# Overlap of the first group's projection and rotary work with the layer-norm and value prologue, with the buffers, semaphores and Vector order that go with it

A Trainium2 kernel in raw Bass, reviewed for correctness before it was run.

## The reference

~~~python
import numpy as np
import jax
import jax.numpy as jnp
def _softmax(x, axis=-1):
    return jax.nn.softmax(x, axis=axis)
def _gelu(x):
    return jax.nn.gelu(x, approximate=True)
def _silu(x):
    return jax.nn.silu(x)
def _sigmoid(x):
    return jax.nn.sigmoid(x)
def _layernorm(x, axis=-1, eps=1e-05):
    m = jnp.mean(x, axis=axis, keepdims=True)
    v = jnp.var(x, axis=axis, keepdims=True)
    return (x - m) / jnp.sqrt(v + eps)
def _scatter_add(tgt, idx, src, axis=0):
    return tgt.at[idx].add(src)
def _segment_sum(src, seg, n):
    return jax.ops.segment_sum(src, seg, n)
kernel_name = 'mk_seq_preln_d1_jaxref_r8_9b32d2'
def setup_inputs(seed: int=0):
    np.random.seed(seed)
    _w = jnp.asarray
    def _L0_attn_setup():
        import jax, jax.numpy as jnp
        import numpy as np
        B, S, E = (2, 256, 256)
        H, KVH, D = (32, 8, 64)
        ROPE_THETA = 10000.0
        def apply_rope(t, pos):
            d = t.shape[-1]
            half = d // 2
            inv_freq = 1.0 / ROPE_THETA ** (jnp.arange(half, dtype=jnp.float32) / half)
            ang = pos[:, None].astype(jnp.float32) * inv_freq[None, :]
            cos = jnp.cos(ang)[None, None]
            sin = jnp.sin(ang)[None, None]
            t1, t2 = (t[..., :half], t[..., half:])
            return jnp.concatenate([t1 * cos - t2 * sin, t1 * sin + t2 * cos], axis=-1).astype(t.dtype)
        key = jax.random.key(seed)
        ks = jax.random.split(key, 5)
        sc = 1.0 / np.sqrt(E)
        return {'x': jax.random.normal(ks[0], (B, S, E), jnp.float32), 'Wq': jax.random.normal(ks[1], (E, H * D), jnp.float32) * sc, 'Wk': jax.random.normal(ks[2], (E, KVH * D), jnp.float32) * sc, 'Wv': jax.random.normal(ks[3], (E, KVH * D), jnp.float32) * sc, 'Wo': jax.random.normal(ks[4], (H * D, E), jnp.float32) * sc}
    _L0_attn_in = _L0_attn_setup()
    def _L0_ffn_setup():
        import jax, jax.numpy as jnp
        import numpy as np
        EPS = 1e-07
        def per_token_quant_int8(x, eps=EPS):
            absmax = jnp.max(jnp.abs(x), axis=-1, keepdims=True)
            scale = jnp.maximum(absmax, eps) / 127.0
            q = jnp.clip(jnp.round(x / scale), -128, 127).astype(jnp.int8)
            return (q, scale)
        key = jax.random.key(seed)
        k1, k2, k3, k4 = jax.random.split(key, 4)
        B, S, IN, OUT = (4, 512, 256, 256)
        x = jax.random.normal(k1, (B, S, IN), dtype=jnp.float32)
        weight = jax.random.randint(k2, (OUT, IN), -127, 128, dtype=jnp.int32).astype(jnp.int8)
        w_scale = jax.random.uniform(k3, (OUT, 1), dtype=jnp.float32) * 0.01 + 0.0001
        bias = jax.random.normal(k4, (OUT,), dtype=jnp.float32)
        return {'x': x, 'weight': weight, 'w_scale': w_scale, 'bias': bias}
    _L0_ffn_in = _L0_ffn_setup()
    _d = {'L0_attn_x': _L0_attn_in['x'], 'L0_attn_Wq': _L0_attn_in['Wq'], 'L0_attn_Wk': _L0_attn_in['Wk'], 'L0_attn_Wv': _L0_attn_in['Wv'], 'L0_attn_Wo': _L0_attn_in['Wo'], 'L0_ffn_weight': _L0_ffn_in['weight'], 'L0_ffn_w_scale': _L0_ffn_in['w_scale'], 'L0_ffn_bias': _L0_ffn_in['bias']}
    _x0 = _d['L0_attn_x']
    _d['L0_attn_x'] = jax.random.normal(jax.random.fold_in(jax.random.key(seed), 1), (4, 512, 256), dtype=_x0.dtype)
    del _x0
    return _d
def reference(L0_attn_x, L0_attn_Wq, L0_attn_Wk, L0_attn_Wv, L0_attn_Wo, L0_ffn_weight, L0_ffn_w_scale, L0_ffn_bias):
    def _L0_attn_ref(x, Wq, Wk, Wv, Wo):
        import jax, jax.numpy as jnp
        import numpy as np
        B, S, E = (2, 256, 256)
        H, KVH, D = (32, 8, 64)
        ROPE_THETA = 10000.0
        def apply_rope(t, pos):
            d = t.shape[-1]
            half = d // 2
            inv_freq = 1.0 / ROPE_THETA ** (jnp.arange(half, dtype=jnp.float32) / half)
            ang = pos[:, None].astype(jnp.float32) * inv_freq[None, :]
            cos = jnp.cos(ang)[None, None]
            sin = jnp.sin(ang)[None, None]
            t1, t2 = (t[..., :half], t[..., half:])
            return jnp.concatenate([t1 * cos - t2 * sin, t1 * sin + t2 * cos], axis=-1).astype(t.dtype)
        b, s, _ = x.shape
        g = H // KVH
        q = (x @ Wq).reshape(b, s, H, D).transpose(0, 2, 1, 3)
        k = (x @ Wk).reshape(b, s, KVH, D).transpose(0, 2, 1, 3)
        v = (x @ Wv).reshape(b, s, KVH, D).transpose(0, 2, 1, 3)
        pos = jnp.arange(s)
        q = apply_rope(q, pos)
        k = apply_rope(k, pos)
        k = jnp.repeat(k, g, axis=1)
        v = jnp.repeat(v, g, axis=1)
        scores = jnp.einsum('bhqd,bhkd->bhqk', q, k) / jnp.sqrt(jnp.float32(D))
        causal = jnp.tril(jnp.ones((s, s), dtype=bool))
        scores = jnp.where(causal[None, None], scores, jnp.finfo(x.dtype).min)
        attn = jax.nn.softmax(scores, axis=-1)
        out = jnp.einsum('bhqk,bhkd->bhqd', attn, v)
        out = out.transpose(0, 2, 1, 3).reshape(b, s, H * D)
        return out @ Wo
    def _L0_ffn_ref(x, weight, w_scale, bias):
        import jax, jax.numpy as jnp
        import numpy as np
        EPS = 1e-07
        def per_token_quant_int8(x, eps=EPS):
            absmax = jnp.max(jnp.abs(x), axis=-1, keepdims=True)
            scale = jnp.maximum(absmax, eps) / 127.0
            q = jnp.clip(jnp.round(x / scale), -128, 127).astype(jnp.int8)
            return (q, scale)
        q, in_scale = per_token_quant_int8(x)
        acc = jnp.einsum('bsk,nk->bsn', q, weight, preferred_element_type=jnp.int32)
        out = acc.astype(jnp.float32) * in_scale * w_scale[:, 0] + bias
        return out.astype(jnp.float16)
    x = L0_attn_x
    x = x + _L0_attn_ref(_layernorm(x, axis=-1), L0_attn_Wq, L0_attn_Wk, L0_attn_Wv, L0_attn_Wo)
    x = x + _L0_ffn_ref(_layernorm(x, axis=-1), L0_ffn_weight, L0_ffn_w_scale, L0_ffn_bias)
    return x
_drawn_inputs = setup_inputs
def setup_inputs(seed=0):
    import zlib
    import numpy as np
    out = dict(_drawn_inputs(seed))
    spreads = {}
    factors = {}
    for name, (base, spread) in spreads.items():
        noise = np.random.default_rng([zlib.crc32(name.encode()), seed]).standard_normal(out[name].shape)
        drawn = base * np.exp(spread * noise) if base else spread * noise
        out[name] = jnp.asarray(drawn.astype(out[name].dtype))
    for name, factor in factors.items():
        out[name] = (out[name] * factor).astype(out[name].dtype)
    return out
~~~

## The kernel before

This version passed the check below.

Parts that the change does not touch are left out, as marked.

~~~python
import numpy as np
import concourse.bass as bass
from concourse import mybir
from contextlib import ExitStack
BATCH, SEQ, EMB = 4, 512, 256
HEADS, KV_HEADS, HEAD_DIM = 32, 8, 64
GROUP_HEADS = HEADS // KV_HEADS
LN_EPS, QUANT_EPS, QUANT_MAX = 1e-5, 1e-7, 127.0
P = 128
TOK_TILES = BATCH * SEQ // P
Q_TILES = SEQ // P
K_TILES = EMB // P
STEPS = BATCH * KV_HEADS
UNITS = Q_TILES * GROUP_HEADS
PROJ_TILES = 3
KEYS = 2
GROUP_COLS = (GROUP_HEADS + 2) * HEAD_DIM
LAG = 3
ATTEND_LAG = 2
PROJECT_AT = {1: 0, 2: 1, 5: 2}
ROTATE_AT = {4: 0, 5: 1, 8: 2}
HIGH_AT = {6: 0, 8: 1, 10: 2}
MASKED = -3.0e38
PROB_SCALE = 2.0 ** 14
VALUE_SCALE = 2.0 ** 10
EXPONENT_BITS = 0x7F800000
LEAST_SUM = 1e-30
ROUND_MAGIC = 1.5 * 2.0 ** 23
HI, LO = 0, 1
WO_STAGES = 6
WO_CHUNKS = HEADS * HEAD_DIM // (2 * P)
DONE_TILES = TOK_TILES - Q_TILES
FINISH_LAG = 4
LN_STEPS = 5
def attention_ffn_kernel(nc: bass.Bass, x: bass.AP, w_group: bass.AP, w_value: bass.AP, w_out: bass.AP,
# ... lines 36 to 38 left out
    ALU, ACT, AX = mybir.AluOpType, mybir.ActivationFunctionType, mybir.AxisListType
# ... lines 40 to 42 left out
    with ctx:
        def sb(name, shape, dt):
            return ctx.enter_context(nc.sbuf_tensor(name, shape, dt))
        def pb(name):
            return ctx.enter_context(nc.psum_tensor(name, [P, 512], f32))
        def sem(name):
            return ctx.enter_context(nc.semaphore(name))
# ... lines 50 to 62 left out
        wg_raw = [sb(f"wg_raw{n}", [P, K_TILES, GROUP_COLS], f32) for n in range(2)]
        wg = [sb(f"wg{n}", [P, 2, K_TILES, GROUP_COLS], f32r) for n in range(2)]
        vg = [sb(f"vg{n}", [P, 2, Q_TILES, HEAD_DIM], f16) for n in range(2)]
        qT = [sb(f"qT{n}", [P, GROUP_HEADS, SEQ], f32r) for n in range(2)]
        kT = [sb(f"kT{n}", [P, 2, SEQ], f32r) for n in range(2)]
        raw = [sb(f"raw{n}", [P, SEQ], f32)[:, :] for n in range(PROJ_TILES)]
        swp = [sb(f"swp{n}", [P, SEQ], f32)[:, :] for n in range(PROJ_TILES)]
        q_hi, q_lo = [wv[:, HI, j, :] for j in range(KEYS)], [wv[:, LO, j, :] for j in range(KEYS)]
        prob = [sb(f"prob{n}", [P, SEQ], f32) for n in range(4)]
        probT = [sb(f"probT{n}", [P, 2, SEQ], f16) for n in range(4)]
        neg_max = sb("neg_max", [P, 4], f32)
        row_sum = sb("row_sum", [P, UNITS * 2], f32)
        row_inv = sb("row_inv", [P, GROUP_HEADS], f32)
        o_norm = sb("o_norm", [P, GROUP_HEADS * HEAD_DIM], f32)
# ... lines 77 to 99 left out
        xn_all = value[:, 0, :, :].bitcast(f32)
        s_bank = [pb(f"s_bank{n}") for n in range(4)]
        t_bank = [pb(f"t_bank{n}") for n in range(2)]
        o_bank = pb("o_bank")
        x_bank = pb("x_bank")
        const_zeroed, const_ready = sem("const_zeroed"), sem("const_ready")
        x_loaded, wv_loaded = sem("x_loaded"), sem("wv_loaded")
        wo_loaded = [sem(f"wo_loaded{n}") for n in range(WO_STAGES)]
        tables_loaded, ffn_loaded = sem("tables_loaded"), sem("ffn_loaded")
        wg_loaded = [sem(f"wg_loaded{n}") for n in range(2)]
        vg_loaded = [sem(f"vg_loaded{n}") for n in range(2)]
        wv_hi, wv_lo, wo_hi, wo_lo = sem("wv_hi"), sem("wv_lo"), sem("wo_hi"), sem("wo_lo")
        wg_hi, wg_lo = sem("wg_hi"), sem("wg_lo")
        stats_done, aggr_done, ln_step, root_done = sem("stats_done"), sem("aggr_done"), sem("ln_step"), sem("root_done")
        xn_ready, xn_turned, xT_hi, xT_lo = sem("xn_ready"), sem("xn_turned"), sem("xT_hi"), sem("xT_lo")
# ... lines 115 to 130 left out
        LAST = STEPS // 2 - 1
# ... lines 132 to 139 left out
        def following(it, par):
            return (it, 1) if par == 0 else (it + 1, 0)
        def tile_no(it, par, j):
            return it * (2 * PROJ_TILES) + (PROJ_TILES * par + j), j, it * 2 + par
        def unit_no(it, par, u):
# ... lines 145 to 157 left out
        @block.sync
        def _(sp):
            for k in range(K_TILES):
                sp.dma_start(raw[k][:, :], w_value[k * P:(k + 1) * P, :]).then_inc(wv_loaded, 16)
            for b in range(BATCH):
                sp.dma_start(resid[:, b * Q_TILES:(b + 1) * Q_TILES, :],
                             x_tiles[:, b * Q_TILES:(b + 1) * Q_TILES, :]).then_inc(x_loaded, 16)
            sp.dma_start(cos[:, :], cos_table).then_inc(tables_loaded, 16)
            sp.dma_start(sin[:, :], sin_table).then_inc(tables_loaded, 16)
            sp.dma_start(fw_raw[:, :, :], ffn_weight.rearrange("(t p) k -> p t k", p=P)).then_inc(ffn_loaded, 16)
            sp.dma_start(fscale[:, :], ffn_scale.rearrange("n o -> o n").partition_broadcast(P)).then_inc(ffn_loaded, 16)
            sp.dma_start(fbias[:, :], ffn_bias.rearrange("(o n) -> o n", o=1).partition_broadcast(P)).then_inc(ffn_loaded, 16)
            for c in range(WO_CHUNKS):
                if c >= WO_STAGES:
                    sp.wait_ge(wo_lo, c - WO_STAGES + 1)
                sp.dma_start(wo_stage[c % WO_STAGES].rearrange("p (t n) -> p t n", n=EMB),
                             w_out[c * 2 * P:(c + 1) * 2 * P, :].rearrange("(t p) n -> p t n", p=P))\
                    .then_inc(wo_loaded[c % WO_STAGES], 16)
            def swap_halves(it, par, j):
                T, ring, _ = tile_no(it, par, j)
                sp.wait_ge(raw_kept, T + 1)
                for q in range(4):
                    o = q ^ 1
                    sp.dma_start(swp[ring][32 * q:32 * q + 32, :], raw[ring][32 * o:32 * o + 32, :])\
                        .then_inc(swapped[ring], 16)
            def place_queries(it, par, j):
                T, _, _ = tile_no(it, par, j)
                sp.wait_ge(lo_kept, T + 1)
                for a in range(2):
                    h = 2 * j + a
                    rows = slice(64 * a, 64 * a + 64)
                    sp.dma_start(qT[par][0:64, h, :].bitcast(f32), q_hi[j][rows, :].bitcast(f32)).then_inc(q_placed[j], 16)
                    sp.dma_start(qT[par][64:128, h, :].bitcast(f32), q_lo[j][rows, :].bitcast(f32)).then_inc(q_placed[j], 16)
            def projected(it, par):
                for j in range(PROJ_TILES):
                    swap_halves(it, par, j)
                place_queries(it, par, 0)
                place_queries(it, par, 1)
            projected(0, 0)
# ... lines 197 to 200 left out
            for t in range(TOK_TILES):
                sp.wait_ge(out_ready, t + 1)
                sp.dma_start(out_tiles[:, t, :], resid[:, t, :]).then_inc(stored, 16)
            sp.wait_ge(stored, 16 * TOK_TILES)
        @block.gpsimd
        def _(pool):
            def load_group_weights(it, par):
                if not (isinstance(it, int) and it == 0):
                    pool.wait_ge(wg_lo, it * 2 + (par - 1))
                g = (it * 2 + par) % KV_HEADS
                nc.gpsimd.dma_start(wg_raw[par][:, :, :],
                             w_group[bass.ds(g, 1), :, :].rearrange("o (k p) n -> p (o k) n", p=P))\
                    .then_inc(wg_loaded[par], 16)
            def load_values(it, par):
                s = it * 2 + par
                b, g = s // KV_HEADS, s % KV_HEADS
                if isinstance(s, int) and s == 0:
                    pool.wait_ge(v_lo, TOK_TILES)
                if not (isinstance(it, int) and it == 0):
                    pool.wait_ge(pv_done, unit_no(it, par, -UNITS))
                for a in (HI, LO):
                    nc.gpsimd.dma_start(vg[par][:, a, :, :], value[:, a, bass.ds(b * Q_TILES, Q_TILES),
                                                                   bass.ds(g * HEAD_DIM, HEAD_DIM)])\
                        .then_inc(vg_loaded[par], 16)
            for par in range(2):
# ... lines 226 to 230 left out
            nc.gpsimd.memset(zero[:, :], 0.0).then_inc(const_zeroed, 1)
            pool.wait_ge(const_zeroed, 4)
            for m in (ident, ident_b):
                nc.gpsimd.affine_select(out=m[:, :], in_=m[:, :], compare_op=ALU.not_equal, fill=1.0, base=0,
# ... lines 235 to 237 left out
            def split_group_weights(it, par):
                t = it * 2 + par
                pool.wait_ge(wg_loaded[par], it * 16 + 16)
                if not (isinstance(it, int) and it == 0):
                    pool.wait_ge(proj_done, it * 6 + (3 * par - 3))
                nc.gpsimd.tensor_tensor(wg[par][:, HI, :, :], wg_raw[par][:, :, :],
                                        zero[:, :].unsqueeze(2).broadcast_to([P, K_TILES, GROUP_COLS]),
                                        ALU.add).then_inc(wg_hi, 1)
                pool.wait_ge(wg_hi, t + 1)
                nc.gpsimd.tensor_tensor(wg[par][:, LO, :, :], wg_raw[par][:, :, :],
                                        wg[par][:, HI, :, :].bitcast(f32), ALU.subtract).then_inc(wg_lo, 1)
            for par in range(2):
                split_group_weights(0, par)
            def rotate_second(it, par, j):
                T, ring, use = tile_no(it, par, j)
                pool.wait_ge(swapped[ring], use * 64 + 64)
                nc.gpsimd.tensor_tensor(swp[ring][:, :], swp[ring][:, :], sin[:, :], ALU.mult).then_inc(rope_second, 1)
                pool.wait_ge(rope_second, T + 1)
                pool.wait_ge(rope_first, T + 1)
                nc.gpsimd.tensor_tensor(raw[ring][:, :], raw[ring][:, :], swp[ring][:, :], ALU.add).then_inc(rope_done, 1)
            def keep_low(it, par, j):
                T, ring, _ = tile_no(it, par, j)
                pool.wait_ge(hi_kept, T + 1)
                high, low = (kT[par][:, HI, :], kT[par][:, LO, :]) if j == KEYS else (q_hi[j], q_lo[j])
                nc.gpsimd.tensor_tensor(low, raw[ring][:, :], high.bitcast(f32), ALU.subtract).then_inc(lo_kept, 1)
            def rotate_and_split(it, par):
                rotate_second(it, par, 0)
                rotate_second(it, par, 1)
                keep_low(it, par, 0)
                rotate_second(it, par, KEYS)
                keep_low(it, par, 1)
                keep_low(it, par, KEYS)
            pool.wait_ge(tables_loaded, 32)
            rotate_and_split(0, 0)
            load_values(0, 0)
# ... lines 273 to 282 left out
            def scale_columns(t):
                pool.wait_ge(product_scaled, t + 1)
                if t >= 2:
                    pool.wait_ge(biased, t - 1)
                nc.gpsimd.tensor_tensor(scaled[t % 2], row_scaled[t % 2], fscale[:, :], ALU.mult).then_inc(out_scaled, 1)
            def add_residual(t):
                pool.wait_ge(biased, t + 1)
                nc.gpsimd.tensor_tensor(resid[:, t, :], resid[:, t, :], ffn16[t % 2], ALU.add).then_inc(out_ready, 1)
            for t in range(TOK_TILES + 1):
                if t < TOK_TILES:
# ... lines 293 to 296 left out
        def _(pe):
            def turn_xn(t):
# ... lines 299 to 301 left out
                for k in range(K_TILES):
                    last = nc.tensor.transpose(s_bank[t % 4][:, k * P:(k + 1) * P],
                                               xn[t % 2][:, k * P:(k + 1) * P], ident[:, :])
                last.then_inc(xn_turned, 1)
            def split_product(out_ap, left, right, n):
                for k in range(n):
                    for a, b in ((HI, HI), (HI, LO), (LO, HI)):
# ... lines 309 to 312 left out
            def values(t):
                pe.wait_ge(xT_lo, t + 1)
                if t == 0:
                    pe.wait_ge(wv_lo, K_TILES)
                if t >= 2:
                    pe.wait_ge(v_lo, t - 1)
                split_product(t_bank[t % 2][:, :],
                              lambda a, k: xT[:, a, k, t * P:(t + 1) * P],
                              lambda b, k: wv[:, b, k, :], K_TILES).then_inc(v_done, 1)
            pe.wait_ge(const_ready, 4)
            pe.wait_ge(wv_step, K_TILES)
            for k in range(K_TILES):
                last = nc.tensor.matmul(o_bank[:, :], ones[:, :], wv_abs[k][:, :], start=(k == 0), stop=(k == K_TILES - 1))
            last.then_inc(wv_summed, 1)
            pe.wait_ge(wv_step, K_TILES + 2)
            for g in range(KV_HEADS):
                for a in range(2):
# ... lines 330 to 332 left out
            last.then_inc(pow_spread, 1)
            turn_xn(0)
            for t in range(TOK_TILES):
                if t + 1 < TOK_TILES:
                    turn_xn(t + 1)
                values(t)
            pe.wait_ge(fw_cast, 1)
            for n in range(K_TILES):
                for k in range(K_TILES):
                    last = nc.tensor.transpose(o_bank[:, :].bitcast(bf16)[:, k * EMB + n * P:k * EMB + (n + 1) * P],
                                               fw_b[:, n, k * P:(k + 1) * P], ident_b[:, :])
            last.then_inc(fw_turned, 1)
            def project(it, par, j):
                b = (it * 2 + par) // KV_HEADS
                cols = slice(j * P, (j + 1) * P)
                if j == 0:
                    pe.wait_ge(wg_lo, it * 2 + (par + 1))
                split_product(x_bank[:, :],
                              lambda a, k: wg[par][:, a, k, cols],
                              lambda c, k: xT[:, c, k, bass.ds(b * SEQ, SEQ)], K_TILES).then_inc(proj_done, 1)
            def scores(it, par, u):
                i, h = query_tile(u // GROUP_HEADS), u % GROUP_HEADS
                U, n = unit_no(it, par, u), (i + 1) * P
                if not (isinstance(U, int) and U < 4):
                    pe.wait_ge(exp_done, U - 3)
                if u == 0:
                    pe.wait_ge(lo_kept, tile_no(it, par, KEYS)[0] + 1)
                if u in (0, 2):
                    pe.wait_ge(q_placed[h // 2], it * 128 + (64 * par + 64))
                bank, q = s_bank[(par * UNITS + u) % 4], qT[par][:, h, i * P:(i + 1) * P]
                nc.tensor.matmul(bank[:, 0:n], q, kT[par][:, HI, 0:n], start=True, stop=False)
# ... lines 364 to 366 left out
            def turn(it, par, u):
                i, U = query_tile(u // GROUP_HEADS), unit_no(it, par, u)
                pe.wait_ge(exp_done, U + 1)
                if not (isinstance(U, int) and U < 2):
                    if u % 4:
                        pe.wait_ge(probT_lo, U if u % 4 == 3 else U - 1)
                    elif not (isinstance(U, int) and U == 4):
                        pe.wait_ge(oT_lo, part_no(it, par, u // 4) - 1)
# ... lines 375 to 392 left out
            def turn_output(it, par, v):
                at_end = isinstance(it, int) and (it, par, v) == (LAST, 1, Q_TILES - 1)
                pe.wait_ge(probT_lo, unit_no(it, par, UNITS if at_end else 4 * v + 6))
                pe.wait_ge(o_normed, part_no(it, par, v) + 1)
                for a in range(2):
                    last = nc.tensor.transpose(output_bank(v)[:, a * P:(a + 1) * P], o_norm[:, a * P:(a + 1) * P], ident[:, :])
                last.then_inc(o_turned, 1)
            def out_product(it, par, v):
                g, J = (it * 2 + par) % KV_HEADS, part_no(it, par, v)
                pe.wait_ge(oT_lo, J + 1)
                split_product(x_bank[:, 0:EMB],
                              lambda a, k: oT[:, a, k * P:(k + 1) * P],
                              lambda c, k: wo[:, c, g * 2 + k, :], 2).then_inc(wo_done, 1)
            for j in range(PROJ_TILES):
                if j >= 1:
                    pe.wait_ge(raw_kept, j)
                project(0, 0, j)
            pe.wait_ge(xT_lo, TOK_TILES)
            for u in range(LAG):
                scores(0, 0, u)
            def step(it, par, first, last):
                nit, npar = following(it, par)
                T = it * 6 + (3 * par + 3)
                J = part_no(it, par, 0)
                for u in range(UNITS):
# ... lines 418 to 422 left out
                    if u in PROJECT_AT and not last:
                        j = PROJECT_AT[u]
                        if j == 1 or first:
                            pe.wait_ge(raw_kept, T + j)
                        else:
                            pe.wait_ge(resid_added, J - 1 if j == 0 else J)
                        project(nit, npar, j)
                    if u % 4 == 0 and not (first and u < 8):
                        if u in (4, 8) and not last:
                            pe.wait_ge(raw_kept, T + (2 if u == 4 else 3))
                        else:
                            pe.wait_ge(resid_added, J + (u // 4 - 2))
# ... lines 435 to 460 left out
            def ffn_product(t):
# ... lines 462 to 467 left out
                last.then_inc(ffn_done, 1)
            pe.wait_ge(fwT_kept, 1)
            turn_quant(0)
            for t in range(TOK_TILES):
# ... lines 472 to 475 left out
        def _(act):
            for k in range(K_TILES):
                act.wait_ge(wv_step, K_TILES + 4 + k)
                nc.scalar.activation(wv[:, HI, k, :], raw[k][:, :], ACT.Copy).then_inc(wv_hi, 1)
            def keep_value(t):
                act.wait_ge(v_done, t + 1)
                nc.scalar.activation(value[:, HI, t, :], t_bank[t % 2][:, :], ACT.Copy).then_inc(v_hi, 1)
            def scale_wo(c):
                if c == 0:
                    act.wait_ge(pow_kept, 1)
                act.wait_ge(wo_loaded[c % WO_STAGES], 16 * (c // WO_STAGES) + 16)
                nc.scalar.activation(wo[:, HI, 2 * c:2 * c + 2, :].rearrange("p t n -> p (t n)"), wo_stage[c % WO_STAGES],
                                     ACT.Copy, scale=pow_rows[:, c:c + 1]).then_inc(wo_hi, 1)
            def root(n, tiles):
                act.wait_ge(ln_step, n * (LN_STEPS + 1) + 1)
                nc.scalar.activation(root_t[:, tiles], ve[:, tiles], ACT.Sqrt).then_inc(root_done, 1)
            root(0, slice(0, TOK_TILES))
            for t in range(TOK_TILES):
                act.wait_ge(xn_turned, t + 1)
                nc.scalar.activation(xT[:, HI, :, t * P:(t + 1) * P],
                                     s_bank[t % 4][:, 0:EMB].rearrange("p (k n) -> p k n", k=K_TILES),
                                     ACT.Copy).then_inc(xT_hi, 1)
                if t >= 1:
                    keep_value(t - 1)
                if t % 2 == 1:
                    scale_wo(t // 2)
            keep_value(TOK_TILES - 1)
            act.wait_ge(fw_turned, 1)
            nc.scalar.activation(fwT[:, :, :].rearrange("p k n -> p (k n)"), o_bank[:, :].bitcast(bf16)[:, 0:2 * EMB],
                                 ACT.Copy).then_inc(fwT_kept, 1)
            def keep_raw(it, par, j):
                T, ring, _ = tile_no(it, par, j)
                act.wait_ge(proj_done, T + 1)
                if not (isinstance(T, int) and T < PROJ_TILES):
                    act.wait_ge(lo_kept, T - 2)
                nc.scalar.activation(raw[ring][:, :], x_bank[:, :], ACT.Copy,
                                     scale=(1.0 if j == KEYS else HEAD_DIM ** -0.5)).then_inc(raw_kept, 1)
            def keep_high(it, par, j):
                T, ring, _ = tile_no(it, par, j)
                act.wait_ge(rope_done, T + 1)
                if not (isinstance(it, int) and it == 0):
                    act.wait_ge(scores_done, unit_no(it, par, -UNITS))
                if j < KEYS and not (isinstance(T, int) and T < PROJ_TILES):
                    act.wait_ge(q_placed[j], it * 128 + 64 * par)
                dst = kT[par][:, HI, :] if j == KEYS else q_hi[j]
                nc.scalar.activation(dst, raw[ring][:, :], ACT.Copy).then_inc(hi_kept, 1)
            def exponentials(it, par, u):
                U, n = unit_no(it, par, u), (query_tile(u // GROUP_HEADS) + 1) * P
                slot = par * UNITS + u
                act.wait_ge(max_done, U + 1)
                if not (isinstance(U, int) and U < 4):
                    act.wait_ge(turned, U - 3)
                nc.scalar.activation(prob[u % 4][:, 0:n], s_bank[slot % 4][:, 0:n], ACT.Exp,
                                     bias=neg_max[:, slot % 4:slot % 4 + 1],
                                     accum_out=row_sum[:, slot:slot + 1]).then_inc(exp_done, 1)
            def keep_probT(it, par, u):
                U, n = unit_no(it, par, u), (query_tile(u // GROUP_HEADS) + 1) * P
                act.wait_ge(turned, U + 1)
                if not (isinstance(U, int) and U < 4):
                    act.wait_ge(pv_done, U - 3)
                nc.scalar.activation(probT[u % 4][:, HI, 0:n], unit_bank(u)[:, 0:n], ACT.Copy,
                                     scale=PROB_SCALE).then_inc(probT_hi, 1)
            def keep_oT(it, par, v):
                J = part_no(it, par, v)
                act.wait_ge(o_turned, J + 1)
                if not (isinstance(J, int) and J == 0):
                    act.wait_ge(wo_done, J)
                nc.scalar.activation(oT[:, HI, :], output_bank(v)[:, 0:EMB], ACT.Copy).then_inc(oT_hi, 1)
            for j in range(PROJ_TILES):
                keep_raw(0, 0, j)
                if j >= 1:
                    keep_high(0, 0, j - 1)
            keep_high(0, 0, 2)
            act.wait_ge(wo_lo, WO_CHUNKS)
            for u in range(LAG - 1):
                exponentials(0, 0, u)
            def step(it, par, first, last):
                nit, npar = following(it, par)
                for u in range(UNITS):
# ... lines 555 to 568 left out
            def scale_tile(t):
                act.wait_ge(scale_step, 2 * (t // Q_TILES) + 2)
                if t >= 2:
                    act.wait_ge(q_rounded, t - 1)
                nc.scalar.activation(q_real[t % 2], xn_all[:, t, :], ACT.Copy,
                                     scale=in_inv[:, t:t + 1]).then_inc(q_scaled, 1)
            def keep_quant(t):
                act.wait_ge(q_turned, t + 1)
                if t >= 2:
                    act.wait_ge(ffn_done, t - 1)
                nc.scalar.activation(qiT[t % 2].rearrange("p k n -> p (k n)"),
                                     t_bank[t % 2][:, :].bitcast(bf16)[:, 0:EMB], ACT.Copy).then_inc(qT_kept, 1)
            def scale_product(t):
                act.wait_ge(ffn_done, t + 1)
                if t >= 2:
                    act.wait_ge(out_scaled, t - 1)
                nc.scalar.activation(row_scaled[t % 2], s_bank[t % 4][:, 0:EMB], ACT.Copy,
                                     scale=in_scale[:, t:t + 1]).then_inc(product_scaled, 1)
# ... lines 587 to 598 left out
        def _(dve):
            def normaliser(n, tiles):
                nc.vector.tensor_scalar(ve[:, tiles], mean_var[:, tiles, 1], LN_EPS, None, ALU.add).then_inc(ln_step, 1)
                dve.wait_ge(root_done, n + 1)
                at = n * (LN_STEPS + 1) + 1
# ... lines 604 to 609 left out
                ):
                    fn(out_ap[:, tiles]).then_inc(ln_step, 1)
                    at += 1
                    dve.wait_ge(ln_step, at)
            def tile_statistics(t):
                nc.vector.bn_stats(stats[:, t, :], resid[:, t, :]).then_inc(stats_done, 1)
            def aggregate(first_tile, end_tile, done):
                for t in range(first_tile, end_tile):
                    dve.wait_ge(stats_done, done + end_tile)
                    nc.vector.bn_aggr(mean_var[:, t, :], stats[:, t, :]).then_inc(aggr_done, 1)
                dve.wait_ge(aggr_done, done + end_tile)
            dve.wait_ge(wv_loaded, 32)
            for k in range(K_TILES):
                nc.vector.scalar_tensor_tensor(out=wv_abs[k][:, :], in0=raw[k][:, :], scalar=-1.0, in1=raw[k][:, :],
                                               op0=ALU.mult, op1=ALU.max).then_inc(wv_step, 1)
            dve.wait_ge(wv_summed, 1)
            nc.vector.tensor_scalar(wv_pow[:, :], o_bank[:, :], LEAST_SUM, None, ALU.max).then_inc(wv_step, 1)
            dve.wait_ge(wv_step, K_TILES + 1)
            bits = wv_pow[:, :].bitcast(mybir.dt.int32)
            nc.vector.tensor_scalar(bits, bits, EXPONENT_BITS, None, ALU.bitwise_and).then_inc(wv_step, 1)
            dve.wait_ge(wv_step, K_TILES + 2)
            nc.vector.reciprocal(wv_inv[:, :], wv_pow[:, :]).then_inc(wv_step, 1)
            dve.wait_ge(wv_step, K_TILES + 3)
            for k in range(K_TILES):
                nc.vector.scalar_tensor_tensor(out=raw[k][:, :], in0=raw[k][:, :], scalar=VALUE_SCALE, in1=wv_inv[:, :],
                                               op0=ALU.mult, op1=ALU.mult).then_inc(wv_step, 1)
            dve.wait_ge(pow_spread, 1)
            nc.vector.tensor_copy(pow_rows[:, :], x_bank[:, 0:KV_HEADS]).then_inc(pow_kept, 1)
            for t in range(TOK_TILES):
                if t == 0:
                    dve.wait_ge(x_loaded, 16 * BATCH)
                tile_statistics(t)
            aggregate(0, TOK_TILES, 0)
            normaliser(0, slice(0, TOK_TILES))
            def value_low(t):
                dve.wait_ge(v_hi, t + 1)
                nc.vector.tensor_tensor(value[:, LO, t, :], t_bank[t % 2][:, :], value[:, HI, t, :],
                                        ALU.subtract).then_inc(v_lo, 1)
            def wo_low(c):
                dve.wait_ge(wo_hi, c + 1)
                nc.vector.scalar_tensor_tensor(out=wo[:, LO, 2 * c:2 * c + 2, :].rearrange("p t n -> p (t n)"),
                                               in0=wo_stage[c % WO_STAGES], scalar=pow_rows[:, c:c + 1],
                                               in1=wo[:, HI, 2 * c:2 * c + 2, :].rearrange("p t n -> p (t n)").bitcast(f32),
                                               op0=ALU.mult, op1=ALU.subtract).then_inc(wo_lo, 1)
            def normalise(t):
                if t >= 2:
                    dve.wait_ge(xn_turned, t - 1)
                nc.vector.tensor_scalar(xn[t % 2], resid[:, t, :], mean_var[:, t, 0:1], rstd[:, t:t + 1],
                                        ALU.subtract, ALU.mult).then_inc(xn_ready, 1)
            normalise(0)
            normalise(1)
            for k in range(K_TILES):
                dve.wait_ge(wv_hi, k + 1)
                nc.vector.tensor_tensor(wv[:, LO, k, :], raw[k][:, :], wv[:, HI, k, :].bitcast(f32),
                                        ALU.subtract).then_inc(wv_lo, 1)
            for t in range(TOK_TILES):
                dve.wait_ge(xT_hi, t + 1)
                cols = slice(t * P, (t + 1) * P)
                nc.vector.tensor_tensor(xT[:, LO, :, cols],
                                        s_bank[t % 4][:, 0:EMB].rearrange("p (k n) -> p k n", k=K_TILES),
                                        xT[:, HI, :, cols].bitcast(f32), ALU.subtract).then_inc(xT_lo, 1)
                if t + 2 < TOK_TILES:
                    normalise(t + 2)
                if t >= 1:
                    value_low(t - 1)
                if t % 2 == 1:
                    wo_low(t // 2)
            value_low(TOK_TILES - 1)
            dve.wait_ge(ffn_loaded, 48)
            nc.vector.tensor_copy(fw_b[:, :, :], fw_raw[:, :, :].bitcast(mybir.dt.int8)).then_inc(fw_cast, 1)
            dve.wait_ge(tables_loaded, 32)
            def rotate_first(it, par, j):
                T, ring, use = tile_no(it, par, j)
                dve.wait_ge(swapped[ring], use * 64 + 64)
                nc.vector.tensor_tensor(raw[ring][:, :], raw[ring][:, :], cos[:, :], ALU.mult).then_inc(rope_first, 1)
            def keep_probT_low(it, par, u):
                U, n = unit_no(it, par, u), (query_tile(u // GROUP_HEADS) + 1) * P
                dve.wait_ge(probT_hi, U + 1)
                nc.vector.scalar_tensor_tensor(out=probT[u % 4][:, LO, 0:n], in0=unit_bank(u)[:, 0:n], scalar=PROB_SCALE,
                                               in1=probT[u % 4][:, HI, 0:n], op0=ALU.mult, op1=ALU.subtract)\
                    .then_inc(probT_lo, 1)
            def maxima(it, par, u):
# ... lines 692 to 695 left out
            def normalise_output(it, par, v):
                J = part_no(it, par, v)
                at = par * UNITS + v * GROUP_HEADS
                dve.wait_ge(pv_done, J * GROUP_HEADS + GROUP_HEADS)
                if not (isinstance(J, int) and J == 0):
                    dve.wait_ge(o_normed, J)
                nc.vector.reciprocal(row_inv[:, :], row_sum[:, at:at + GROUP_HEADS]).then_inc(inv_done, 1)
                dve.wait_ge(inv_done, J + 1)
                if not (isinstance(J, int) and J == 0):
                    dve.wait_ge(o_turned, J)
                heads = lambda ap: ap.rearrange("p (h d) -> p h d", d=HEAD_DIM)
                nc.vector.scalar_tensor_tensor(out=heads(o_norm[:, :]), in0=heads(o_bank[:, 0:GROUP_HEADS * HEAD_DIM]),
                                               scalar=1.0 / (PROB_SCALE * VALUE_SCALE),
                                               in1=row_inv[:, :].unsqueeze(2).broadcast_to([P, GROUP_HEADS, HEAD_DIM]),
                                               op0=ALU.mult, op1=ALU.mult).then_inc(o_normed, 1)
            def keep_oT_low(it, par, v):
                J = part_no(it, par, v)
# ... lines 713 to 715 left out
            def add_product(it, par, v):
                J = part_no(it, par, v)
                b = (it * 2 + par) // KV_HEADS
                dve.wait_ge(wo_done, J + 1)
                if not (isinstance(J, int) and J == 0):
                    dve.wait_ge(resid_added, J)
                tile = resid[:, bass.ds(b * Q_TILES + query_tile(v), 1), :].rearrange("p o n -> p (o n)")
                nc.vector.tensor_tensor(tile, x_bank[:, 0:EMB], tile, ALU.add).then_inc(resid_added, 1)
            for j in range(PROJ_TILES):
                rotate_first(0, 0, j)
            for u in range(LAG):
                maxima(0, 0, u)
            def step(it, par, first, last):
                nit, npar = following(it, par)
                for u in range(UNITS):
                    if u % 4 == 1 and not (first and u < 8):
# ... lines 732 to 755 left out
            def prepare(b):
                tiles = slice(b * Q_TILES, (b + 1) * Q_TILES)
                for t in range(b * Q_TILES, (b + 1) * Q_TILES):
                    nc.vector.tensor_scalar(xn_all[:, t, :], resid[:, t, :], mean_var[:, t, 0:1], rstd[:, t:t + 1],
                                            ALU.subtract, ALU.mult).then_inc(xn_ready, 1)
                for t in range(b * Q_TILES, (b + 1) * Q_TILES):
                    dve.wait_ge(xn_ready, TOK_TILES + t + 1)
# ... lines 763 to 765 left out
                nc.vector.tensor_scalar(in_scale[:, tiles], in_scale[:, tiles], QUANT_EPS, 1.0 / QUANT_MAX,
                                        ALU.max, ALU.mult).then_inc(scale_step, 1)
                dve.wait_ge(scale_step, 2 * b + 1)
                nc.vector.reciprocal(in_inv[:, tiles], in_scale[:, tiles]).then_inc(scale_step, 1)
            def round_tile(t):
                dve.wait_ge(q_scaled, t + 1)
                nc.vector.tensor_scalar(q_magic[t % 2], q_real[t % 2], QUANT_MAX, ROUND_MAGIC,
                                        ALU.min, ALU.add).then_inc(q_rounded, 1)
            def to_whole(t):
                dve.wait_ge(q_rounded, t + 1)
# ... lines 776 to 779 left out
            def add_bias(t):
                dve.wait_ge(out_scaled, t + 1)
                if t >= 2:
                    dve.wait_ge(out_ready, t - 1)
                nc.vector.tensor_tensor(ffn16[t % 2], scaled[t % 2], fbias[:, :], ALU.add).then_inc(biased, 1)
            prepare(0)
            add_product(LAST, 1, Q_TILES - 1)
# ... lines 787 to 802 left out
_OUTS = [((BATCH, SEQ, EMB), "float32")]
# ... lines 804 to 810 left out
def kernel(**inputs):
# ... lines 812 to 823 left out
    for name, v in ins:
        arrays[f"in_{name}"] = v
        args.append(nc.dram_tensor(f"in_{name}", v.shape, mybir.dt.from_np(v.dtype), kind="ExternalInput").ap())
    for i, (shape, dtype) in enumerate(_OUTS):
        args.append(nc.dram_tensor(f"out_{i}", shape, mybir.dt.from_np(np.dtype(dtype)), kind="ExternalOutput").ap())
# ... lines 829 to 832 left out
~~~

## The change

The first step's query and key projections used to start only after all sixteen token tiles had been normalised, turned and multiplied by the value weights. They need only batch 0, so the change threads `project`, `keep_raw`, `rotate_first` and `keep_high` for step (0, 0) into the token loop at fixed tiles. Because `wv` is still being read then, the first step's query halves go to the idle `qT[1]`. The input load also gets one semaphore per batch, the statistics run while the value weights are being summed, and the reciprocal of a power of two becomes exponent arithmetic.

~~~diff
--- before.py
+++ after.py
@@ -19,8 +19,12 @@
 ATTEND_LAG = 2
 PROJECT_AT = {1: 0, 2: 1, 5: 2}
 ROTATE_AT = {4: 0, 5: 1, 8: 2}
 HIGH_AT = {6: 0, 8: 1, 10: 2}
+PROJECT_FIRST = {4: 0, 6: 1, 8: 2}
+RAW_FIRST = {5: 0, 7: 1, 9: 2}
+ROTATE_FIRST = {8: 0, 9: 1, 11: 2}
+HIGH_FIRST = {10: 0, 12: 1, 14: 2}
 MASKED = -3.0e38
 PROB_SCALE = 2.0 ** 14
 VALUE_SCALE = 2.0 ** 10
 EXPONENT_BITS = 0x7F800000
@@ -66,9 +70,12 @@
         qT = [sb(f"qT{n}", [P, GROUP_HEADS, SEQ], f32r) for n in range(2)]
         kT = [sb(f"kT{n}", [P, 2, SEQ], f32r) for n in range(2)]
         raw = [sb(f"raw{n}", [P, SEQ], f32)[:, :] for n in range(PROJ_TILES)]
         swp = [sb(f"swp{n}", [P, SEQ], f32)[:, :] for n in range(PROJ_TILES)]
-        q_hi, q_lo = [wv[:, HI, j, :] for j in range(KEYS)], [wv[:, LO, j, :] for j in range(KEYS)]
+        def query_parts(it, par, j):
+            if isinstance(it, int) and (it, par) == (0, 0):
+                return qT[1][:, j, :], qT[1][:, 2 + j, :]
+            return wv[:, HI, j, :], wv[:, LO, j, :]
         prob = [sb(f"prob{n}", [P, SEQ], f32) for n in range(4)]
         probT = [sb(f"probT{n}", [P, 2, SEQ], f16) for n in range(4)]
         neg_max = sb("neg_max", [P, 4], f32)
         row_sum = sb("row_sum", [P, UNITS * 2], f32)
@@ -102,9 +109,9 @@
         t_bank = [pb(f"t_bank{n}") for n in range(2)]
         o_bank = pb("o_bank")
         x_bank = pb("x_bank")
         const_zeroed, const_ready = sem("const_zeroed"), sem("const_ready")
-        x_loaded, wv_loaded = sem("x_loaded"), sem("wv_loaded")
+        x_loaded, wv_loaded = [sem(f"x_loaded{b}") for b in range(BATCH)], sem("wv_loaded")
         wo_loaded = [sem(f"wo_loaded{n}") for n in range(WO_STAGES)]
         tables_loaded, ffn_loaded = sem("tables_loaded"), sem("ffn_loaded")
         wg_loaded = [sem(f"wg_loaded{n}") for n in range(2)]
         vg_loaded = [sem(f"vg_loaded{n}") for n in range(2)]
@@ -160,9 +167,9 @@
             for k in range(K_TILES):
                 sp.dma_start(raw[k][:, :], w_value[k * P:(k + 1) * P, :]).then_inc(wv_loaded, 16)
             for b in range(BATCH):
                 sp.dma_start(resid[:, b * Q_TILES:(b + 1) * Q_TILES, :],
-                             x_tiles[:, b * Q_TILES:(b + 1) * Q_TILES, :]).then_inc(x_loaded, 16)
+                             x_tiles[:, b * Q_TILES:(b + 1) * Q_TILES, :]).then_inc(x_loaded[b], 16)
             sp.dma_start(cos[:, :], cos_table).then_inc(tables_loaded, 16)
             sp.dma_start(sin[:, :], sin_table).then_inc(tables_loaded, 16)
             sp.dma_start(fw_raw[:, :, :], ffn_weight.rearrange("(t p) k -> p t k", p=P)).then_inc(ffn_loaded, 16)
             sp.dma_start(fscale[:, :], ffn_scale.rearrange("n o -> o n").partition_broadcast(P)).then_inc(ffn_loaded, 16)
@@ -182,13 +189,17 @@
                         .then_inc(swapped[ring], 16)
             def place_queries(it, par, j):
                 T, _, _ = tile_no(it, par, j)
                 sp.wait_ge(lo_kept, T + 1)
+                if isinstance(it, int) and (it, par) == (0, 1):
+                    sp.wait_ge(q_placed[1 - j], 64)
+                    sp.wait_ge(q_placed[j], 64)
+                q_hi, q_lo = query_parts(it, par, j)
                 for a in range(2):
                     h = 2 * j + a
                     rows = slice(64 * a, 64 * a + 64)
-                    sp.dma_start(qT[par][0:64, h, :].bitcast(f32), q_hi[j][rows, :].bitcast(f32)).then_inc(q_placed[j], 16)
-                    sp.dma_start(qT[par][64:128, h, :].bitcast(f32), q_lo[j][rows, :].bitcast(f32)).then_inc(q_placed[j], 16)
+                    sp.dma_start(qT[par][0:64, h, :].bitcast(f32), q_hi[rows, :].bitcast(f32)).then_inc(q_placed[j], 16)
+                    sp.dma_start(qT[par][64:128, h, :].bitcast(f32), q_lo[rows, :].bitcast(f32)).then_inc(q_placed[j], 16)
             def projected(it, par):
                 for j in range(PROJ_TILES):
                     swap_halves(it, par, j)
                 place_queries(it, par, 0)
@@ -213,10 +224,10 @@
                     .then_inc(wg_loaded[par], 16)
             def load_values(it, par):
                 s = it * 2 + par
                 b, g = s // KV_HEADS, s % KV_HEADS
-                if isinstance(s, int) and s == 0:
-                    pool.wait_ge(v_lo, TOK_TILES)
+                if isinstance(s, int) and s < 2:
+                    pool.wait_ge(v_lo, TOK_TILES if s else Q_TILES)
                 if not (isinstance(it, int) and it == 0):
                     pool.wait_ge(pv_done, unit_no(it, par, -UNITS))
                 for a in (HI, LO):
                     nc.gpsimd.dma_start(vg[par][:, a, :, :], value[:, a, bass.ds(b * Q_TILES, Q_TILES),
@@ -257,9 +268,9 @@
                 nc.gpsimd.tensor_tensor(raw[ring][:, :], raw[ring][:, :], swp[ring][:, :], ALU.add).then_inc(rope_done, 1)
             def keep_low(it, par, j):
                 T, ring, _ = tile_no(it, par, j)
                 pool.wait_ge(hi_kept, T + 1)
-                high, low = (kT[par][:, HI, :], kT[par][:, LO, :]) if j == KEYS else (q_hi[j], q_lo[j])
+                high, low = (kT[par][:, HI, :], kT[par][:, LO, :]) if j == KEYS else query_parts(it, par, j)
                 nc.gpsimd.tensor_tensor(low, raw[ring][:, :], high.bitcast(f32), ALU.subtract).then_inc(lo_kept, 1)
             def rotate_and_split(it, par):
                 rotate_second(it, par, 0)
                 rotate_second(it, par, 1)
@@ -318,8 +329,16 @@
                     pe.wait_ge(v_lo, t - 1)
                 split_product(t_bank[t % 2][:, :],
                               lambda a, k: xT[:, a, k, t * P:(t + 1) * P],
                               lambda b, k: wv[:, b, k, :], K_TILES).then_inc(v_done, 1)
+            def project(it, par, j):
+                b = (it * 2 + par) // KV_HEADS
+                cols = slice(j * P, (j + 1) * P)
+                if j == 0:
+                    pe.wait_ge(wg_lo, it * 2 + (par + 1))
+                split_product(x_bank[:, :],
+                              lambda a, k: wg[par][:, a, k, cols],
+                              lambda c, k: xT[:, c, k, bass.ds(b * SEQ, SEQ)], K_TILES).then_inc(proj_done, 1)
             pe.wait_ge(const_ready, 4)
             pe.wait_ge(wv_step, K_TILES)
             for k in range(K_TILES):
                 last = nc.tensor.matmul(o_bank[:, :], ones[:, :], wv_abs[k][:, :], start=(k == 0), stop=(k == K_TILES - 1))
@@ -335,22 +354,21 @@
             for t in range(TOK_TILES):
                 if t + 1 < TOK_TILES:
                     turn_xn(t + 1)
                 values(t)
+                if t in PROJECT_FIRST:
+                    j = PROJECT_FIRST[t]
+                    if j == 0:
+                        pe.wait_ge(pow_kept, 1)
+                    else:
+                        pe.wait_ge(raw_kept, j)
+                    project(0, 0, j)
             pe.wait_ge(fw_cast, 1)
             for n in range(K_TILES):
                 for k in range(K_TILES):
                     last = nc.tensor.transpose(o_bank[:, :].bitcast(bf16)[:, k * EMB + n * P:k * EMB + (n + 1) * P],
                                                fw_b[:, n, k * P:(k + 1) * P], ident_b[:, :])
             last.then_inc(fw_turned, 1)
-            def project(it, par, j):
-                b = (it * 2 + par) // KV_HEADS
-                cols = slice(j * P, (j + 1) * P)
-                if j == 0:
-                    pe.wait_ge(wg_lo, it * 2 + (par + 1))
-                split_product(x_bank[:, :],
-                              lambda a, k: wg[par][:, a, k, cols],
-                              lambda c, k: xT[:, c, k, bass.ds(b * SEQ, SEQ)], K_TILES).then_inc(proj_done, 1)
             def scores(it, par, u):
                 i, h = query_tile(u // GROUP_HEADS), u % GROUP_HEADS
                 U, n = unit_no(it, par, u), (i + 1) * P
                 if not (isinstance(U, int) and U < 4):
@@ -402,12 +420,8 @@
                 pe.wait_ge(oT_lo, J + 1)
                 split_product(x_bank[:, 0:EMB],
                               lambda a, k: oT[:, a, k * P:(k + 1) * P],
                               lambda c, k: wo[:, c, g * 2 + k, :], 2).then_inc(wo_done, 1)
-            for j in range(PROJ_TILES):
-                if j >= 1:
-                    pe.wait_ge(raw_kept, j)
-                project(0, 0, j)
             pe.wait_ge(xT_lo, TOK_TILES)
             for u in range(LAG):
                 scores(0, 0, u)
             def step(it, par, first, last):
@@ -488,22 +502,8 @@
                                      ACT.Copy, scale=pow_rows[:, c:c + 1]).then_inc(wo_hi, 1)
             def root(n, tiles):
                 act.wait_ge(ln_step, n * (LN_STEPS + 1) + 1)
                 nc.scalar.activation(root_t[:, tiles], ve[:, tiles], ACT.Sqrt).then_inc(root_done, 1)
-            root(0, slice(0, TOK_TILES))
-            for t in range(TOK_TILES):
-                act.wait_ge(xn_turned, t + 1)
-                nc.scalar.activation(xT[:, HI, :, t * P:(t + 1) * P],
-                                     s_bank[t % 4][:, 0:EMB].rearrange("p (k n) -> p k n", k=K_TILES),
-                                     ACT.Copy).then_inc(xT_hi, 1)
-                if t >= 1:
-                    keep_value(t - 1)
-                if t % 2 == 1:
-                    scale_wo(t // 2)
-            keep_value(TOK_TILES - 1)
-            act.wait_ge(fw_turned, 1)
-            nc.scalar.activation(fwT[:, :, :].rearrange("p k n -> p (k n)"), o_bank[:, :].bitcast(bf16)[:, 0:2 * EMB],
-                                 ACT.Copy).then_inc(fwT_kept, 1)
             def keep_raw(it, par, j):
                 T, ring, _ = tile_no(it, par, j)
                 act.wait_ge(proj_done, T + 1)
                 if not (isinstance(T, int) and T < PROJ_TILES):
@@ -516,10 +516,28 @@
                 if not (isinstance(it, int) and it == 0):
                     act.wait_ge(scores_done, unit_no(it, par, -UNITS))
                 if j < KEYS and not (isinstance(T, int) and T < PROJ_TILES):
                     act.wait_ge(q_placed[j], it * 128 + 64 * par)
-                dst = kT[par][:, HI, :] if j == KEYS else q_hi[j]
+                dst = kT[par][:, HI, :] if j == KEYS else query_parts(it, par, j)[0]
                 nc.scalar.activation(dst, raw[ring][:, :], ACT.Copy).then_inc(hi_kept, 1)
+            root(0, slice(0, TOK_TILES))
+            for t in range(TOK_TILES):
+                act.wait_ge(xn_turned, t + 1)
+                nc.scalar.activation(xT[:, HI, :, t * P:(t + 1) * P],
+                                     s_bank[t % 4][:, 0:EMB].rearrange("p (k n) -> p k n", k=K_TILES),
+                                     ACT.Copy).then_inc(xT_hi, 1)
+                if t >= 1:
+                    keep_value(t - 1)
+                if t % 2 == 1:
+                    scale_wo(t // 2)
+                if t in RAW_FIRST:
+                    keep_raw(0, 0, RAW_FIRST[t])
+                if t in HIGH_FIRST:
+                    keep_high(0, 0, HIGH_FIRST[t])
+            keep_value(TOK_TILES - 1)
+            act.wait_ge(fw_turned, 1)
+            nc.scalar.activation(fwT[:, :, :].rearrange("p k n -> p (k n)"), o_bank[:, :].bitcast(bf16)[:, 0:2 * EMB],
+                                 ACT.Copy).then_inc(fwT_kept, 1)
             def exponentials(it, par, u):
                 U, n = unit_no(it, par, u), (query_tile(u // GROUP_HEADS) + 1) * P
                 slot = par * UNITS + u
                 act.wait_ge(max_done, U + 1)
@@ -540,13 +558,8 @@
                 act.wait_ge(o_turned, J + 1)
                 if not (isinstance(J, int) and J == 0):
                     act.wait_ge(wo_done, J)
                 nc.scalar.activation(oT[:, HI, :], output_bank(v)[:, 0:EMB], ACT.Copy).then_inc(oT_hi, 1)
-            for j in range(PROJ_TILES):
-                keep_raw(0, 0, j)
-                if j >= 1:
-                    keep_high(0, 0, j - 1)
-            keep_high(0, 0, 2)
             act.wait_ge(wo_lo, WO_CHUNKS)
             for u in range(LAG - 1):
                 exponentials(0, 0, u)
             def step(it, par, first, last):
@@ -621,26 +634,27 @@
             dve.wait_ge(wv_loaded, 32)
             for k in range(K_TILES):
                 nc.vector.scalar_tensor_tensor(out=wv_abs[k][:, :], in0=raw[k][:, :], scalar=-1.0, in1=raw[k][:, :],
                                                op0=ALU.mult, op1=ALU.max).then_inc(wv_step, 1)
+            for t in range(TOK_TILES):
+                if t % Q_TILES == 0:
+                    dve.wait_ge(x_loaded[t // Q_TILES], 16)
+                tile_statistics(t)
+            aggregate(0, TOK_TILES, 0)
             dve.wait_ge(wv_summed, 1)
             nc.vector.tensor_scalar(wv_pow[:, :], o_bank[:, :], LEAST_SUM, None, ALU.max).then_inc(wv_step, 1)
             dve.wait_ge(wv_step, K_TILES + 1)
             bits = wv_pow[:, :].bitcast(mybir.dt.int32)
             nc.vector.tensor_scalar(bits, bits, EXPONENT_BITS, None, ALU.bitwise_and).then_inc(wv_step, 1)
             dve.wait_ge(wv_step, K_TILES + 2)
-            nc.vector.reciprocal(wv_inv[:, :], wv_pow[:, :]).then_inc(wv_step, 1)
+            nc.vector.tensor_scalar(wv_inv[:, :].bitcast(mybir.dt.int32), bits, -1.0, 254.0 * 2 ** 23,
+                                    ALU.mult, ALU.add).then_inc(wv_step, 1)
             dve.wait_ge(wv_step, K_TILES + 3)
             for k in range(K_TILES):
                 nc.vector.scalar_tensor_tensor(out=raw[k][:, :], in0=raw[k][:, :], scalar=VALUE_SCALE, in1=wv_inv[:, :],
                                                op0=ALU.mult, op1=ALU.mult).then_inc(wv_step, 1)
             dve.wait_ge(pow_spread, 1)
             nc.vector.tensor_copy(pow_rows[:, :], x_bank[:, 0:KV_HEADS]).then_inc(pow_kept, 1)
-            for t in range(TOK_TILES):
-                if t == 0:
-                    dve.wait_ge(x_loaded, 16 * BATCH)
-                tile_statistics(t)
-            aggregate(0, TOK_TILES, 0)
             normaliser(0, slice(0, TOK_TILES))
             def value_low(t):
                 dve.wait_ge(v_hi, t + 1)
                 nc.vector.tensor_tensor(value[:, LO, t, :], t_bank[t % 2][:, :], value[:, HI, t, :],
@@ -655,8 +669,12 @@
                 if t >= 2:
                     dve.wait_ge(xn_turned, t - 1)
                 nc.vector.tensor_scalar(xn[t % 2], resid[:, t, :], mean_var[:, t, 0:1], rstd[:, t:t + 1],
                                         ALU.subtract, ALU.mult).then_inc(xn_ready, 1)
+            def rotate_first(it, par, j):
+                T, ring, use = tile_no(it, par, j)
+                dve.wait_ge(swapped[ring], use * 64 + 64)
+                nc.vector.tensor_tensor(raw[ring][:, :], raw[ring][:, :], cos[:, :], ALU.mult).then_inc(rope_first, 1)
             normalise(0)
             normalise(1)
             for k in range(K_TILES):
                 dve.wait_ge(wv_hi, k + 1)
@@ -673,16 +691,15 @@
                 if t >= 1:
                     value_low(t - 1)
                 if t % 2 == 1:
                     wo_low(t // 2)
+                if t in ROTATE_FIRST:
+                    if ROTATE_FIRST[t] == 0:
+                        dve.wait_ge(tables_loaded, 32)
+                    rotate_first(0, 0, ROTATE_FIRST[t])
             value_low(TOK_TILES - 1)
             dve.wait_ge(ffn_loaded, 48)
             nc.vector.tensor_copy(fw_b[:, :, :], fw_raw[:, :, :].bitcast(mybir.dt.int8)).then_inc(fw_cast, 1)
-            dve.wait_ge(tables_loaded, 32)
-            def rotate_first(it, par, j):
-                T, ring, use = tile_no(it, par, j)
-                dve.wait_ge(swapped[ring], use * 64 + 64)
-                nc.vector.tensor_tensor(raw[ring][:, :], raw[ring][:, :], cos[:, :], ALU.mult).then_inc(rope_first, 1)
             def keep_probT_low(it, par, u):
                 U, n = unit_no(it, par, u), (query_tile(u // GROUP_HEADS) + 1) * P
                 dve.wait_ge(probT_hi, U + 1)
                 nc.vector.scalar_tensor_tensor(out=probT[u % 4][:, LO, 0:n], in0=unit_bank(u)[:, 0:n], scalar=PROB_SCALE,
@@ -720,10 +737,8 @@
                 if not (isinstance(J, int) and J == 0):
                     dve.wait_ge(resid_added, J)
                 tile = resid[:, bass.ds(b * Q_TILES + query_tile(v), 1), :].rearrange("p o n -> p (o n)")
                 nc.vector.tensor_tensor(tile, x_bank[:, 0:EMB], tile, ALU.add).then_inc(resid_added, 1)
-            for j in range(PROJ_TILES):
-                rotate_first(0, 0, j)
             for u in range(LAG):
                 maxima(0, 0, u)
             def step(it, par, first, last):
                 nit, npar = following(it, par)
~~~

## The check

The check is the build for the chip, then a run in the instruction-level simulator with its race detector on. The run must end, and the outputs must be finite and agree with the reference within bounds. The ways it can end:

A. it passes
B. a data race: two accesses to the same memory (SBUF, PSUM or DRAM) that nothing orders, a PSUM bank conflict among them
C. a semaphore race: a wait that different increments can meet, or an increment or clear that is not ordered with a wait and can change what the wait sees
D. deadlock or hang: instructions wait on each other for ever, whether the build finds the cycle, the simulator stops, or the run times out
E. NaN or inf turns up in an output or on the way
F. wrong values: finite, but they differ from the reference by more than the check allows
G. a read of memory that was never written or still holds another tile's data, or an access out of bounds
H. the build refuses the kernel: no space, an operand or instruction that the hardware rules do not allow, or a check of the builder such as low-precision accumulation
I. the chip stops the program with an error

## The review, before the run

**Query halves in `qT[1]`.** ACT and Pool write slots 0–3 for step (0, 0), and SP copies them into `qT[0]`. The next writer is `place_queries(0, 1, j)`. Each slot pair it overwrites holds parts of both tiles, so one `q_placed` wait would not do. SP waits for both: `q_placed[1 - j]` and `q_placed[j]` at 64, which is four DMAs of 16 each. For j = 1, `q_placed[0]` may already be climbing to 128, but 64 was observed before those DMAs were issued. These waits require (0, 1) to arrive as Python ints; `following(0, 0)` gives that, though SP's own loop is not shown.

**`wv`.** It is next written by `keep_high(0, 1, ·)`. ACT has by then passed `keep_value(TOK_TILES - 1)`, which needs `v_done` 16, so PE has finished reading. Pool's low half follows `hi_kept`.

**`x_bank`.** The spread powers are read by Vector before `pow_kept`, and `project(0, 0, 0)` waits on it. Projections 1 and 2 wait for `raw_kept` 1 and 2. Step (0, 1) waits for 3.

**`raw[0]`, `raw[1]`.** They held the value weights. `keep_raw` waits on `proj_done`; PE reached that only after `wv_lo` 2 in `values(0)`, so Vector's last read is ordered.

**`xT`.** `project` reads columns 0–511. `values(4)` has already waited for `xT_lo` 5, and later tiles write other columns.

**Deadlock, by tile.**
- PE projects after `values(4)`, which needs ACT and Vector only through tile 4. ACT blocks for it at tile 5, after its `xT_hi`, `keep_value` and `scale_wo`, so Vector can finish tile 5.
- `project` 1 at tile 6 needs `raw_kept` 1 from ACT tile 5. `project` 2 at tile 8 needs `raw_kept` 2 from ACT tile 7.
- `rotate_first` at Vector tiles 8, 9 and 11 needs swaps fed by ACT tiles 5, 7 and 9. SP's remaining `wo` chunks need only `wo_lo` 1 and 2, from tiles 1 and 3.
- `keep_high` at ACT tiles 10, 12 and 14 needs `rope_done` 1, 2 and 3. Pool's third rotation follows `keep_low(0)`, which needs `hi_kept` 1 from tile 10. No cycle.

**Counts.** `raw_kept`, `rope_first`, `rope_done`, `hi_kept` and `lo_kept` still rise in order 1, 2, 3. `wv_step` still ends at 7, matching ACT's waits at 6 and 7.

**Value loads.** The first reads only tiles 0–3 and waits for `v_lo` 4; Vector's low part already waited on `v_hi`. The second waits for 16 and covers all later loads.

**Input load.** Each `x_loaded[b]` has one DMA of 16 and one wait of 16. This avoids counting partial completions of several DMAs on one semaphore, the danger the Trainium skill's "DMA: Bandwidth & Descriptors" page describes.

**Exponent arithmetic.** `bits` is E·2^23. The result (254 − E)·2^23 is exact in fp32 even though the integer passes 2^24, because the significand has at most eight bits. `LEAST_SUM` keeps E above zero. The Trainium skill's "VectorE: DVE Perf Modes" page says integers are converted to fp32, which these values survive. `dve.wait_ge(wv_step, K_TILES + 2)` orders the read.

**Dtypes and initialisation.** `qT[1]` is f32r and each part is [128, 512], which the existing `bitcast(f32)` uses accept. The DMAs read it only after `lo_kept`.

**Least trust.** The definitions of `wo_stage`, `xn` and the `wv_*` scratch are not shown. The visible allocations already take 192 KiB per partition, so these almost certainly share storage. `swp`, `raw[2]`, `qT[1]` and `kT[0]` are now written while `xn` and `wo_stage` are live, to tile 15. Formerly `fw_cast` ordered all of that. If a stage or `xn` lies in one of these buffers, it is a race. `act.wait_ge(wo_lo, WO_CHUNKS)` directly before `exponentials` suggests `prob` holds stages. Moving the query halves away from `wv` suggests that aliases were considered. This suspicion is not closed by a visible line, but nothing visible supports a collision.

A 0.69, B 0.17, C 0.02, D 0.03, E 0.01, F 0.03, G 0.01, H 0.03, I 0.01

Forecast: A.

## The result

The version passed the check.

## Why

The run shows only that the whole version passes. No single wait was removed in any run, so the slips below are traced from the code and not run.

**`wv` and the query halves.** At its tile 10, ACT has passed only `keep_value(9)`, so it knows `v_done` 10 while PE still has `values` to run that read `wv`. `query_parts` therefore returns `qT[1]` slots for step (0, 0). Writing `wv[:, HI, 0, :]` there, as before, would have overlapped those reads. For step (0, 1), ACT has passed `keep_value(TOK_TILES - 1)`, so PE has finished with `wv`.

**Reuse of `qT[1]`.** Tile j sits in slots j and 2 + j, while `place_queries(0, 1, j)` writes slots 2j and 2j + 1, which hold parts of both tiles. SP waits for both `q_placed` semaphores at 64, four DMAs of 16 each. A longer chain exists too. PE's `scores(0, 0, u)` for u = 0 and 2 wait for `q_placed[0]` and `q_placed[1]` at 64 before `step` issues any projection of (0, 1), and `lo_kept` 4 follows from that projection. Whether the direct waits were needed is not run.

**`x_bank`.** Vector's copy of the spread powers increments `pow_kept`, and `project(0, 0, 0)` waits for it. Projections 1 and 2 wait for `raw_kept` 1 and 2, so each follows ACT's read of the one before.

**Placement by tile.** `project(0, 0, 0)` needs token tiles 0 to 3, and `values(4)` has waited for `xT_lo` 5. ACT waits for `proj_done` 1 at its tile 5, after the copy that gives `xT_hi` 6. With that `keep_raw` at ACT tile 3, the cycle would close: ACT's `xT_hi` 5 comes later in ACT's code than the `proj_done` wait, Vector needs it for `xT_lo` 5, and PE's `values(4)` needs that before it projects.

The same holds for `keep_high(0, 0, 0)`. It waits for `rope_done` 1, which needs Vector's `rotate_first` at tile 8. That follows the wait for `xT_hi` 9, which ACT gives at tile 8. ACT's tile 10 is safe; its tile 7 would have stopped for ever.

**Input semaphores.** Each `x_loaded[b]` carries one DMA and one wait of 16. With one shared semaphore, waits of 16, 32 and 48 could have been met by parts of different transfers.

**Value loads.** The first load takes token tiles 0 to 3 and waits for `v_lo` 4. The second waits for 16, and Pool's program order carries that to later loads.

**Exponent arithmetic.** The input is E·2^23 and the output (254 − E)·2^23. Both fit fp32 exactly although they exceed 2^24. `LEAST_SUM` keeps E at 27 or more, so the result is at most 227·2^23; it would stay below 2^31 for any E from 0 to 254.

**Not settled.** Which names share storage with `wo_stage` and `xn` is in lines left out. The pass shows that no collision was reported, not which layout avoids it.

## On a chip

The new exponent step feeds int32 values above 2^24 through Vector arithmetic that the Trainium skill's "VectorE: DVE Perf Modes" page gives as fp32 inside, with integers exact only below 2^24. These values need few significant bits, so the code suggests an exact result, but no chip run is shown.

## The review in hindsight

The forecast was right. The step that decided it was the trace by tile: where ACT blocks on `proj_done`, and what it has already released to Vector by then. Together with the `pow_kept` wait and the slot count for `qT[1]`, this closed the risky places that the printed lines can settle.

Two statements were too strong. "so one `q_placed` wait would not do" overlooks that PE's first `scores` already wait for both semaphores at 64 before any (0, 1) projection, so a longer chain leads to `lo_kept` 4. Following that wait backwards would have shown it.

"The visible allocations already take 192 KiB per partition" is not what the printed `sb(...)` lines give; they sum to about 73 KiB. A figure close to it is reached by also sizing `resid`, `xT`, `value`, `wv` and `wo` from their uses, which adds about 120 KiB. The suspicion of shared storage was reasonable, and it was rightly left open.

## What to carry to other kernels

When work is moved earlier into a loop, list for each engine what it has released before each new wait, and check that the holder needs nothing later from the waiter. Look again at every scratch buffer the moved work uses, since a later starting point may have been all that kept its old readers away. When one wait for several DMAs is split up, give each DMA its own semaphore, because partial completions of different transfers add up on a shared one.
